# A change to a kernel

A Trainium2 kernel in raw Bass. Each change is traced through the code before it is run; then its result is given, and at the end why.

## The inputs

From the reference program:

~~~python
kernel_name = 'mk_conv_seq_d2_conv_nhwc256_87b617'
~~~

The reference program's inputs, by name, type and shape:

~~~text
x: float32 [4, 64, 64, 256]
L0_conv_norm_g: float32 [256]
L0_conv_norm_b: float32 [256]
L0_conv_in_proj_W: float32 [256, 768]
L0_conv_fwd_xproj_W: float32 [384, 64]
L0_conv_fwd_dt_W: float32 [48, 384]
L0_conv_fwd_dt_b: float32 [384]
L0_conv_fwd_A_log: float32 [384, 8]
L0_conv_fwd_D: float32 [384]
L0_conv_bwd_xproj_W: float32 [384, 64]
L0_conv_bwd_dt_W: float32 [48, 384]
L0_conv_bwd_dt_b: float32 [384]
L0_conv_bwd_A_log: float32 [384, 8]
L0_conv_bwd_D: float32 [384]
L0_conv_dw_kernel: float32 [3, 3, 1, 384]
L0_conv_pw_W: float32 [384, 384]
L0_conv_gate: float32 [384]
L0_conv_out_W: float32 [384, 256]
L0_conv_norm2_g: float32 [256]
L0_conv_norm2_b: float32 [256]
L0_conv_fuse_W1: float32 [256, 512]
L0_conv_fuse_b1: float32 [512]
L0_conv_fuse_W2: float32 [512, 256]
L0_conv_fuse_b2: float32 [256]
L1_conv_Wf: float32 [256, 32]
L1_conv_bf: float32 [32]
L1_conv_Wg: float32 [256, 32]
L1_conv_bg: float32 [32]
L1_conv_Wh: float32 [256, 256]
L1_conv_bh: float32 [256]
L1_conv_Wo: float32 [256, 256]
L1_conv_bo: float32 [256]
L1_conv_gamma: float32 [1]
~~~

## The kernel

This version passes the check below. Parts that the changes do not touch are left out, as marked.

~~~python
from contextlib import ExitStack
import concourse.bass as bass
from concourse import mybir
ALU = mybir.AluOpType
ACT = mybir.ActivationFunctionType
AX = mybir.AxisListType
F32 = mybir.dt.float32
F32R = mybir.dt.float32r
P = 128
B, H, W, C = 4, 64, 64, 256
INNER = 384
STATES = 8
RANK = 48
CK = C // 8
EPS = 1e-5
KB = C // P
CB = INNER // P
TOK = 512
TILES = B * H * W // TOK
PER_IMAGE = H * W // TOK
ROWS = TOK // W
T = 4
# ... lines 23 to 65 stand in the diff
    return tile - 1 if step in NEXT_JOBS else tile
def jobs_of(it):
    if exact(it) and it == -1:
# ... lines 69 to 72 left out
def front_job(tile, step):
    it = iteration_of(tile, step)
    return jobs_before(it) + jobs_of(it).index(step) + 1
# ... lines 76 to 79 left out
    at = jobs_of(it).index(step)
# ... lines 81 to 85 left out
    last = max(j for j in range(len(jobs)) if j % FRONT_BANKS == at)
    return jobs_before(it) - len(jobs) + last + 1, jobs[last]
def back_job(g, step):
    return len(BACK_JOBS) * g + BACK_JOBS.index(step) + 1
def emptied(g, step):
# ... lines 91 to 103 stand in the diff
    ctx = ExitStack()
    with ctx:
        def sb(name, shape, dt=F32):
            return ctx.enter_context(nc.sbuf_tensor(name, shape, dt))
        def sem(name):
            return ctx.enter_context(nc.semaphore(name))
        gamma_sb = keep["gamma"]
        ident, ones = keep["ident"], keep["ones"]
        in_w = [sb(f"in_w{i}", [P, KB, 2 * INNER], F32R) for i in range(2)]
        xproj_w = [sb(f"xproj_w{i}", [P, KB, P], F32R) for i in range(2)]
        dt_w = sb("dt_w", [P, INNER])
        pw_w = sb("pw_w", [P, CB, INNER])
        out_w = sb("out_w", [P, CB, C])
        w1 = sb("w1", [P, KB, 2 * C])
        w2 = sb("w2", [P, 2 * KB, C])
# ... lines 119 to 129 stand in the diff
        mix = sb("mix", [P, 4, CB])
        fg_bias = sb("fg_bias", [P, 1])
# ... lines 132 to 138 stand in the diff
        b2_bc = sb("b2_bc", [P, C])
        res_bc = keep["res_bc"]
        xf = sb("xf", [P, T + 1, C])
# ... lines 142 to 145 left out
        xnt = [sb(f"xnt{i}", [P, KB, 2, TOK // 2 + W], F32R) for i in range(2)]
        xp = sb("xp", [P, CB, ROWS + 2, W + 2])
        proj_sb = sb("proj_sb", [P, TOK])
# ... lines 149 to 182 stand in the diff
        stats1_ok = sem("stats1_ok")
        std1_ok = sem("std1_ok")
        front_full = sem("front_full")
# ... lines 186 to 198 stand in the diff
        stats2_ok = sem("stats2_ok")
        std2_ok = sem("std2_ok")
        bias2_ok = sem("bias2_ok")
        back_full = sem("back_full")
# ... lines 203 to 205 left out
        fg_ok = sem("fg_ok")
        v_high = sem("v_high")
        fg_stored = sem("fg_stored")
        v_stored = sem("v_stored")
# ... lines 210 to 221 left out
        def iterations(eng, body, after=2):
# ... lines 223 to 272 left out
        def _(pe):
            def turn(out, in_):
                return pe.transpose(out, in_, ident[:, :])
            def front(step, f, par):
# ... lines 277 to 330 left out
                elif kind == "pw":
                    if i == "0":
                        pe.wait_ge(front_out, front_job(f, "conv2"))
                    for cb in range(CB):
# ... lines 335 to 350 stand in the diff
                    return
                kind, i = step[:-1], int(step[-1])
                at = BACK_JOBS.index(step)
# ... lines 354 to 398 left out
                elif kind == "fg":
                    if i == 0:
                        pe.wait_ge(back_act, emptied(g, "x1t1")[1])
# ... lines 402 to 404 left out
                elif kind == "v":
                    for t in range(2):
                        for kb in range(KB):
                            t4 = 2 * i + t
# ... lines 409 to 435 stand in the diff
                        else:
                            front(step, tile, 1 - par if where == "next" else par)
            iterations(pe, body)
        @block.scalar
        def _(act):
            def front(step, f, par):
                if step == "ln1_std":
                    act.wait_ge(stats1_ok, 5 * f + 2)
                    nc.scalar.activation(std1[:, :, :], mv1[:, :, 1:2], ACT.Sqrt, bias=eps[:, :]).then_inc(std1_ok, 1)
# ... lines 445 to 449 left out
                act.wait_ge(front_full, front_job(f, job))
# ... lines 451 to 453 left out
                elif job == "xnth":
                    last = nc.scalar.activation(xnt[0][:, :, :, TOK // 2:], bank[:, 0:KB * P].rearrange(
                        "p (kb h n) -> p kb h n", kb=KB, h=2), ACT.Copy)
                elif job.startswith("inx"):
# ... lines 458 to 465 stand in the diff
                    last = nc.scalar.activation(xp[:, cb, dr * (ROWS + 1), 1:W + 1], bank[:, TOK // 2:TOK // 2 + W],
                                                ACT.Identity, scale=edge[:, bass.ds(2 * f + dr, 1)],
                                                bias=halo_bias[:, dr, cb:cb + 1])
                elif job == "proj":
                    last = nc.scalar.activation(proj_sb[:, :], bank[:, :], ACT.Identity, bias=proj_bias[:, :])
                elif job == "bct":
                    if not (exact(f) and f < 2):
                        act.wait_ge(state_ok, TILE_OPS * (f - 1))
                    src = bank[:, :].rearrange("p (t d r) -> p t d r", t=T, d=2)[:, :, :, RANK:RANK + 2 * STATES]
                    last = nc.scalar.activation(bc[:, par, :, :, :], src, ACT.Copy)
# ... lines 476 to 486 stand in the diff
                        act.wait_ge(back_dve, emptied(f - 1, f"yt{cb}")[1])
                    for dr in range(2):
                        src = xp[:, cb, 1 + dr:dr + ROWS:2, 1:W + 1].rearrange("p wr (wc dc) -> p dc wr wc", dc=2)
# ... lines 490 to 493 left out
                    last = nc.scalar.activation(q_sb[:, cb, :], bank[:, :], ACT.Silu,
                                                bias=in_bias[:, CB + cb:CB + cb + 1])
                elif job.startswith("pw"):
# ... lines 497 to 508 stand in the diff
                    act.wait_ge(stats2_ok, 5 * g + 2)
                    nc.scalar.activation(std2[:, :, :], mv2[:, :, 1:2], ACT.Sqrt, bias=eps[:, :]).then_inc(std2_ok, 1)
# ... lines 511 to 515 left out
                act.wait_ge(back_full, back_job(g, step))
                if step.startswith("h2t"):
                    nc.scalar.activation(xt[:, i, :], bank[:, :], ACT.Identity, scale=col[:, g2_c[i]:g2_c[i] + 1],
                                         bias=col[:, b2_c[i]:b2_c[i] + 1]).then_inc(back_act, 1)
                elif step.startswith("w1"):
                    nc.scalar.activation(hid[:, i, :], bank[:, :], ACT.Gelu,
                                         bias=col[:, fb1_c[i]:fb1_c[i] + 1]).then_inc(back_act, 1)
                elif step.startswith("x1t"):
                    nc.scalar.activation(xt[:, i, :], bank[:, :], ACT.Copy).then_inc(back_act, 1)
# ... lines 525 to 559 stand in the diff
                        else:
                            front(step, tile, 1 - par if where == "next" else par)
            iterations(act, body)
# ... lines 563 to 594 stand in the diff
            def norm_step(what, tile, x_in, out, n, stats, mv, std, shift, ok, std_ok):
                base = 5 * tile
                if what == "stats":
# ... lines 598 to 607 left out
                elif what == "shift":
                    dve.wait_ge(ok, base + 3)
                    last = nc.vector.scalar_tensor_tensor(shift[:, :, :], mv[:, :, 0:1], -1.0, std[:, :, :],
# ... lines 611 to 616 stand in the diff
                last.then_inc(ok, 1)
            def front(step, f, par):
                if step.startswith("ln1") and step != "ln1_std":
                    if step == "ln1_stats":
                        dve.wait_ge(x_loaded, 96 * (f + 1))
                        if not (exact(f) and f == 0):
                            dve.wait_ge(front_out, front_job(f - 1, "inx5"))
# ... lines 624 to 652 left out
            def back(step, g, par):
# ... lines 654 to 674 left out
                if step.startswith("yt"):
                    if i == 0:
                        dve.wait_ge(r_ok, CB * g + CB)
                    nc.vector.scalar_tensor_tensor(y_ch[:, i, :], bank[:, :], mix[:, 0, i:i + 1], r_sb[:, i, :],
                                                   ALU.mult, ALU.add).then_inc(y_half, 1)
                    dve.wait_ge(y_half, CB * g + i + 1)
                    nc.vector.tensor_tensor(y_ch[:, i, :], y_ch[:, i, :], q_sb[:, i, :],
                                            ALU.mult).then_inc(back_dve, 1)
                else:
                    half = xb[:, 2 * i:2 * i + 2, :].rearrange("p t c -> p (t c)")
                    if step == "out0":
                        dve.wait_ge(xb_loaded, 16 * T * (g + 1))
# ... lines 687 to 765 stand in the diff
                        due += late
                    for step, tile, where in sum(due, []):
                        if where == "back":
                            back(step, tile, 1 - par)
                        else:
                            front(step, tile, 1 - par if where == "next" else par)
            iterations(dve, body)
def prepare(nc, w, m):
    ctx = ExitStack()
    with ctx:
        def sem(name):
            return ctx.enter_context(nc.semaphore(name))
# ... lines 778 to 792 stand in the diff
        dve_ok = sem("dve_ok")
        pe_ok = sem("pe_ok")
        split_done, split_done_dve = sem("split_done"), sem("split_done_dve")
        def channels(v):
            return v.rearrange("(b p) -> p b", p=P)
        def rows(v):
            return v.rearrange("(b p) n -> p b n", p=P)
        loads = [
            (in_raw, rows(w["in_proj_W"])),
            (m["pw_w"][:, :, :], rows(w["pw_W"])), (m["out_w"][:, :, :], rows(w["out_W"])),
            (m["w1"][:, :, :], rows(w["fuse_W1"])), (m["w2"][:, :, :], rows(w["fuse_W2"])),
            (xproj_raw[:, :, 0:64], rows(w["fwd_xproj_W"])), (xproj_raw[:, :, 64:128], rows(w["bwd_xproj_W"])),
            (m["dt_w"][0:RANK, :], w["fwd_dt_W"]), (m["dt_w"][64:64 + RANK, :], w["bwd_dt_W"]),
# ... lines 806 to 809 left out
        for i, (weight, bias) in enumerate((("Wf", "bf"), ("Wg", "bg"))):
            loads.append((m["fg_w"][:, :, i * CK:(i + 1) * CK], rows(w[weight])))
# ... lines 812 to 823 stand in the diff
        n_loads = len(loads) + len(vectors)
        with nc.Block() as block:
            @block.sync
            def _(sp):
                for dst, src in loads:
# ... lines 829 to 839 stand in the diff
                pool.wait_ge(built, 2)
                nc.gpsimd.affine_select(out=ident[:, :], in_=ident[:, :], compare_op=ALU.not_equal, fill=1.0,
                                        base=0, pattern=[[-1, P]], channel_multiplier=1).then_inc(built, 1)
                nc.gpsimd.memset(m["edge"][:, 0:2 * TILES:2 * PER_IMAGE], 0.0)
                nc.gpsimd.memset(m["edge"][:, 2 * PER_IMAGE - 1:2 * TILES:2 * PER_IMAGE], 0.0).then_inc(built, 1)
            @block.scalar
            def _(act):
# ... lines 847 to 854 stand in the diff
                pe.wait_ge(loaded, 16 * n_loads)
                for jb in range(KB):
                    for cb in range(KB):
                        mm = pe.transpose(ps[0][:, (jb * KB + cb) * P:(jb * KB + cb + 1) * P],
                                          wh[:, cb, jb * P:(jb + 1) * P], ident[:, :])
                mm.then_inc(pe_ok, 1)
# ... lines 861 to 887 left out
                mm.then_inc(pe_ok, 1)
            @block.vector
# ... lines 890 to 902 stand in the diff
                for jb in range(KB):
# ... lines 904 to 907 left out
                nc.vector.tensor_copy(m["in_bias"][:, :], psB[0][:, 0:2 * CB])
                nc.vector.tensor_copy(in_gt[:, 0:2, :], psD[0][:, :].rearrange("p (cb n) -> p cb n", cb=2))
                nc.vector.tensor_copy(in_gt[:, 2, :], psD[1][:, 0:KB * P]).then_inc(split_done, 1)
                dve.wait_ge(pe_ok, 4)
# ... lines 912 to 918 stand in the diff
                    for tap in range(9):
# ... lines 920 to 926 stand in the diff
                dve.wait_ge(dve_ok, 2)
                nc.vector.tensor_tensor(mix[:, 2, :], mix[:, 3, :], mix[:, 0, :], ALU.mult)
                dve.wait_ge(pe_ok, 2)
                nc.vector.tensor_copy(m["value_w"][:, :, :].rearrange("p b c -> p (b c)"), ps[1][:, :])
                nc.vector.tensor_tensor(bo_bc, bo_bc, ps[2][:, 0:C], ALU.add).then_inc(dve_ok, 1)
                dve.wait_ge(dve_ok, 3)
                nc.vector.tensor_scalar(m["res_bc"][:, :], bo_bc, m["gamma_sb"][:, 0:1], None,
                                        ALU.mult).then_inc(dve_ok, 1)
# ... lines 935 to 943 left out
    ctx = ExitStack()
    with ctx:
        def sb(name, shape, dt=F32):
            return ctx.enter_context(nc.sbuf_tensor(name, shape, dt))
        def ps(name):
            return ctx.enter_context(nc.psum_tensor(name, [P, 512], F32))
        def sem(name):
            return ctx.enter_context(nc.semaphore(name))
        ident, ones, gamma_sb = keep["ident"], keep["ones"], keep["gamma"]
# ... lines 953 to 980 left out
        exp_ok = sem("exp_ok")
# ... lines 982 to 1199 left out
def build(nc, x, w, out):
# ... lines 1201 to 1204 left out
    with ExitStack() as ctx:
        keep = {
            "ident": ctx.enter_context(nc.sbuf_tensor("ident", [P, P], F32)),
            "ones": ctx.enter_context(nc.sbuf_tensor("ones", [P, P], F32)),
            "gamma": ctx.enter_context(nc.sbuf_tensor("gamma_sb", [P, 1], F32)),
            "res_bc": ctx.enter_context(nc.sbuf_tensor("res_bc", [P, C], F32)),
# ... lines 1211 to 1233 left out
~~~

## The check

Each version is built for the chip and then run in the instruction-level simulator with its race detector on. The run must end, and the outputs must be finite and agree with the reference within bounds. A version can fail by a data race, a semaphore race, a deadlock, NaN or inf, wrong values, a read of memory that it has not written, or a refusal by the build. The simulator fills memory that was never written with NaN and refuses most reads of bytes that still belong to an earlier tile. The race detector takes semaphore waits and drains, with what follows from them, as order. Queue order serves between TensorE's matmuls and transposes, except in the row-tile case below; on another engine it does not order a compute instruction's write after an earlier compute instruction's read, whatever the distance. It also counts as data races, when nothing orders them, two engines on one PSUM bank and 32-partition quadrant, reads included; two matmuls from different row tiles of one tiling mode into one bank and quadrant; and two Pool instructions in which different Q7 cores both read or both write the same 16 partitions, the cores being counted from each operand's start partition. A wait on an engine's compute instruction covers its earlier compute instructions. Most reads of SBUF or PSUM bytes last written under another tensor's name are refused, padding included.

## Change 1, to the kernel above

~~~diff
--- before.py
+++ after.py
@@ -23,43 +23,61 @@
 SPLIT = 3 * CK
 TICKS = 48
 OWN = {
-    0: ["dtb0"], 1: ["dtb1"], 2: ["dtb2"], 5: ["z0"], 6: ["z1"], 8: ["z2", "conv0a"], 10: ["conv0b"],
-    11: ["conv0c"], 12: ["utb0"], 13: ["conv1a"], 14: ["utb1"], 15: ["conv1b"], 16: ["utb2"], 17: ["conv1c"],
-    18: ["utb3"], 19: ["conv2a"], 20: ["conv2b"], 21: ["conv2c"], 27: ["pw0"], 29: ["pw1"], 30: ["pw2"],
+    5: ["dtb0"], 6: ["z0", "dtb1"], 7: ["z1", "dtb2"], 8: ["z2", "dtb3", "conv0a"], 10: ["conv0b"],
+    11: ["conv0c", "umb0", "umb1"], 13: ["conv1a"], 14: ["umb2", "umb3"], 15: ["conv1b"], 17: ["conv1c"],
+    19: ["conv2a"], 20: ["conv2b"], 21: ["conv2c"], 27: ["pw0"], 28: ["pw1"], 29: ["pw2"],
 }
 NEXT = {
     10: ["ln1_stats"], 11: ["ln1_mean"], 14: ["ln1_std"], 15: ["ln1_rstd"], 16: ["ln1_shift"],
-    17: ["ln1_norm"], 21: ["xnt0"], 22: ["xnt1"], 23: ["xnth"], 26: ["proj"], 28: ["bct"],
-    29: ["gd_mul", "inx0"], 31: ["inx1", "gd_sum"], 32: ["inx2"], 33: ["inx3"], 34: ["inx4"], 35: ["inx5"],
-    36: ["dtf0"], 37: ["dtf1"], 38: ["dtf2"], 42: ["utf0"], 43: ["utf1"], 44: ["utf2"], 45: ["utf3"],
+    17: ["ln1_norm"], 21: ["xnt0"], 22: ["xnt1"], 23: ["xnth"], 25: ["proj"], 27: ["bct"],
+    28: ["gd_mul"], 30: ["inx0", "inx1", "gd_sum"], 31: ["inx2", "inx3"], 32: ["xk0", "inx4"], 33: ["inx5", "xk1"],
+    34: ["dtf0"], 35: ["dtf1", "xk2"], 36: ["dtf2"], 37: ["dtf3"],
+    42: ["umf0", "umf1"], 45: ["umf2", "umf3"],
 }
 BACK = {
     2: ["yt0"], 4: ["yt1"], 6: ["yt2"], 9: ["out0"], 10: ["out1"], 11: ["ln2_stats"], 12: ["ln2_mean"],
     14: ["ln2_std"], 15: ["ln2_rstd"], 16: ["ln2_shift"], 17: ["ln2_norm"], 21: ["h2t0"], 22: ["h2t1"],
-    24: ["w10"], 25: ["w11"], 26: ["w12"], 28: ["w13"], 32: ["w20"], 34: ["w21"], 38: ["x1t0"], 39: ["x1t1"],
+    26: ["w10"], 27: ["w11"], 28: ["w12"], 29: ["w13"], 32: ["w20"], 34: ["w21"], 38: ["x1t0"], 39: ["x1t1"],
     43: ["fg0"], 44: ["v0"], 46: ["v1"],
 }
-DECAYS_AT = [3, 9, 14, 20, 26, 32, 39, 43]
+CHAINS = 2 * STATES
+SLOT = TICKS // CHAINS
+EXP_AT = {1: 1, 4: 2, 5: 3, 9: 4, 12: 5, 16: 6, 18: 7, 21: 8, 24: 9, 26: 10, 31: 11, 33: 12, 38: 13, 40: 14, 43: 15}
+EXP_FIRST = 46
+RING = 4
 def steps_in_order(*tables):
     return [s for tick in range(TICKS) for table in tables for s in table.get(tick, [])]
-NOT_PSUM = ("ln1", "ln2", "gd")
+NOT_PSUM = ("ln1", "ln2", "gd", "um")
 def psum_jobs(*tables):
     return [s.removesuffix("c") for s in steps_in_order(*tables)
             if not s.startswith(NOT_PSUM) and not (s.startswith("conv") and s[-1] in "ab")]
 NEXT_JOBS, OWN_JOBS, FRONT_JOBS = psum_jobs(NEXT), psum_jobs(OWN), psum_jobs(OWN, NEXT)
 BACK_JOBS = psum_jobs(BACK)
 LAG = 1
-FRONT_BANKS, BACK_BANKS, DECAY_BANKS = 3, 2, 3
+FRONT_BANKS, BACK_BANKS, STATE_BANKS = 3, 2, 3
 BY_DVE = ("yt", "out", "w2", "v")
 SPLIT_JOBS = 3
-PAIR_OPS = [["p1a"], ["p1b", "s1a"], ["s1b", "p2a", "y1a"], ["p2b", "s2a", "y1b"], ["p3a", "s2b", "y2a"],
-            ["p3b", "y3a", "y2b", "y3b"]]
-PAIR_LIST = [op for tick in PAIR_OPS for op in tick]
-PAIRS = STATES // 2
-FIRST_OPS = 2
-DIR_OPS = PAIRS * len(PAIR_LIST) + FIRST_OPS
-TILE_OPS = 2 * DIR_OPS
-FILLS = 6
+FIRST_HALF = ["p1", "s1", "y1", "p2"]
+SECOND_HALF = ["s2", "y2", "p3", "y3"]
+def slot_ops(q):
+    ops = []
+    for i in range(4):
+        ops.append((q, FIRST_HALF[i]))
+        if q == 0 and i < 2:
+            ops.append((0, f"e{i}"))
+        if q > 0:
+            ops.append((q - 1, SECOND_HALF[i]))
+    if q == STATES + 1:
+        ops += [(1, "e0"), (1, "e1")]
+    if q == CHAINS - 1:
+        ops += [(q, op) for op in SECOND_HALF]
+    return ops
+TILE_LIST = [op for q in range(CHAINS) for op in slot_ops(q)]
+TILE_OPS = len(TILE_LIST)
+def part_of_slot(q, j):
+    ops = slot_ops(q)
+    cut = [len(ops) * i // SLOT for i in range(SLOT + 1)]
+    return ops[cut[j]:cut[j + 1]]
 def exact(k):
     return isinstance(k, int)
 def iteration_of(tile, step):
@@ -91,13 +109,12 @@
     dve = step.startswith(BY_DVE)
     same = [s for s in BACK_JOBS if s.startswith(BY_DVE) == dve]
     return dve, len(same) * g + same.index(step) + 1
-def state_op(k, d, pair, op):
-    at = PAIR_LIST.index(op) + 1
-    if pair > 0:
-        at += FIRST_OPS
-    else:
-        at += (PAIR_LIST.index(op) >= 1) + (PAIR_LIST.index(op) >= 3)
-    return TILE_OPS * k + DIR_OPS * d + pair * len(PAIR_LIST) + at
+def state_op(k, q, op):
+    return TILE_OPS * k + TILE_LIST.index((q, op)) + 1
+def chain_done(k, q, op):
+    return state_op(k, q, op) if q >= 0 else state_op(k - 1, q + CHAINS, op)
+def multiplied(f, d, t):
+    return 2 * T * f + T * d + t + 1
 def token_of(d, j):
     return j if d == 0 else T - 1 - j
 def layer0(nc, keep, x, w, f_d, g_d, v_d, xres_d):
@@ -119,11 +136,10 @@
         fg_w = sb("fg_w", [P, KB, 2 * CK])
         value_w = sb("value_w", [P, KB, C])
         conv_w = sb("conv_w", [P, CB, 9, P])
-        n_cols = 4 * KB + 5 * CB + 4 + KB
+        n_cols = 4 * KB + 3 * CB + 4 + KB
         col = sb("col", [P, n_cols])
         at = iter(range(n_cols))
         g1_c, b1_c, g2_c, b2_c = ([next(at) for _ in range(KB)] for _ in range(4))
-        dtb_c = [[next(at) for _ in range(CB)] for _ in range(2)]
         df_c, db_c, gate_c = ([next(at) for _ in range(CB)] for _ in range(3))
         fb1_c = [next(at) for _ in range(4)]
         bh_c = [next(at) for _ in range(KB)]
@@ -132,7 +148,9 @@
         in_bias = sb("in_bias", [P, 2 * CB])
         proj_bias = sb("proj_bias", [P, 1])
         halo_bias = sb("halo_bias", [P, 2, CB])
-        decay = sb("decay", [P, CB, 2, STATES])
+        rates = sb("rates", [P, 2, STATES, INNER])
+        dtb_row = sb("dtb_row", [2, 2, INNER], F32R)
+        two = sb("two", [2, P], F32R)
         taps = sb("taps", [P, CB, 9])
         eps = sb("eps", [P, 1])
         edge = sb("edge", [P, 2 * TILES])
@@ -149,34 +167,36 @@
         bc = sb("bc", [P, 2, T, 2, 2 * STATES])
         bcm = sb("bcm", [P, 2, 2, 2, STATES])
         direct = sb("direct", [P, 2, 2, 2, 1])
-        dt = sb("dt", [P, 2, CB, TOK])
-        ut = sb("ut", [P, CB, TOK])
+        dt = sb("dt", [P, 2, T, INNER])
+        x_win = sb("x_win", [P, T, INNER])
         u = sb("u", [P, 2, T, INNER])
         gel = sb("gel", [P, 2, TOK])
         q_sb = sb("q_sb", [P, CB, TOK])
         r_sb = sb("r_sb", [P, CB, TOK])
-        dec = sb("dec", [P, 2, 2, CB, 3, P])
-        p_st = sb("p_st", [P, 2, INNER])
-        s_st = sb("s_st", [P, 2, INNER])
+        dec = sb("dec", [P, RING, T - 1, INNER])
         y_tok = sb("y_tok", [P, 2, T, INNER])
         y_ch = sb("y_ch", [P, CB, TOK])
         conv_sb = y_ch
+        x_ch = y_ch
         xb = sb("xb", [P, T, C])
         stats2 = sb("stats2", [P, T, 6])
         mv2 = sb("mv2", [P, T, 2])
         std2 = sb("std2", [P, T, 1])
         shift2 = sb("shift2", [P, T, 1])
-        h2 = sb("h2", [P, T, C])
         xt = sb("xt", [P, KB, TOK])
         hid = sb("hid", [P, 2 * KB, TOK])
-        fg_raw = sb("fg_raw", [P, TOK])
+        h2 = hid[:, 0:2, :].rearrange("p i (t c) -> p (i t) c", t=2)
+        v_st = hid[:, :, :].bitcast(F32R).rearrange("p (i t) c -> p i t c", i=2)
+        fg_raw = gel[:, 0, :]
         fg_hi = sb("fg_hi", [P, TOK], F32R)
         fg_lo = sb("fg_lo", [P, TOK], F32R)
-        v_st = sb("v_st", [P, 2, 2, 2 * C], F32R)
         psF = [ctx.enter_context(nc.psum_tensor(f"psF{i}", [P, 512], F32)) for i in range(FRONT_BANKS)]
         psB = [ctx.enter_context(nc.psum_tensor(f"psB{i}", [P, 512], F32)) for i in range(BACK_BANKS)]
-        psD = [ctx.enter_context(nc.psum_tensor(f"psD{i}", [P, 512], F32)) for i in range(DECAY_BANKS)]
+        psS = [ctx.enter_context(nc.psum_tensor(f"psS{i}", [P, 512], F32)) for i in range(STATE_BANKS)]
+        rates_loaded = sem("rates_loaded")
         prepare(nc, w, locals())
+        def state(q):
+            return psS[q % STATE_BANKS][:, 0:INNER] if q < CHAINS - 1 else dec[:, q % RING, 0, :]
         x_tok = x.rearrange("b (j wr dr) (wc dc) c -> (b j) dr dc wr wc c", wr=ROWS // 2, dr=2, dc=2)
         x_row = x.rearrange("b h w c -> (b h) w c")
         x_loaded = sem("x_loaded")
@@ -186,13 +206,14 @@
         front_out = sem("front_out")
         split_ok = sem("split_ok")
         halo_ok = sem("halo_ok")
+        rates_ok = sem("rates_ok")
         u_mul = sem("u_mul")
+        arg_ok = sem("arg_ok")
         direct_ok = sem("direct_ok")
         skip_ok = sem("skip_ok")
         gel_ok = sem("gel_ok")
         r_ok = sem("r_ok")
-        dec_ok = sem("dec_ok")
-        dec_full = sem("dec_full")
+        exp_ok = sem("exp_ok")
         state_ok = sem("state_ok")
         y_half = sem("y_half")
         xb_loaded = sem("xb_loaded")
@@ -335,16 +356,15 @@
                         mm = pe.matmul(bank[:, :], pw_w[:, cb, int(i) * P:int(i) * P + P], conv_sb[:, cb, :],
                                        start=cb == 0, stop=cb == CB - 1)
                 elif step.startswith("dt"):
-                    d, cb = "fb".index(step[2]), int(step[3])
+                    d, t = "fb".index(step[2]), int(step[3])
                     r0 = 64 * d
-                    mm = pe.matmul(bank[:, :], dt_w[r0:r0 + RANK, cb * P:(cb + 1) * P],
-                                   proj_sb[r0:r0 + RANK, :], start=True, stop=True)
-                elif step.startswith("ut"):
-                    d, t = "fb".index(step[2]), int(step[3])
-                    if t == 0:
-                        pe.wait_ge(u_mul, 6 * f + 3 * (d + 1))
-                    for cb in range(CB):
-                        mm = turn(bank[:, cb * P:(cb + 1) * P], ut[:, cb, t * P:(t + 1) * P])
+                    pe.matmul(bank[:, 0:INNER], proj_sb[r0:r0 + RANK, t * P:(t + 1) * P],
+                              dt_w[r0:r0 + RANK, :], start=True, stop=False)
+                    mm = pe.matmul(bank[:, 0:INNER], two[:, :], dtb_row[:, d, :], start=False, stop=True)
+                elif kind == "xk":
+                    pe.wait_ge(front_out, front_job(f, f"inx{2 * int(i) + 1}"))
+                    for t in range(T):
+                        mm = turn(bank[:, t * P:(t + 1) * P], x_ch[:, int(i), t * P:(t + 1) * P])
                 mm.then_inc(front_full, 1)
             def back(step, g, par):
                 if step.startswith(NOT_PSUM):
@@ -409,27 +429,8 @@
                             mm = pe.matmul(bank[:, t * C:(t + 1) * C], xt[:, kb, t4 * P:(t4 + 1) * P],
                                            value_w[:, kb, :], start=kb == 0, stop=kb == KB - 1)
                 mm.then_inc(back_full, 1)
-            def turn_decays(k, par, pair8, j):
-                d, pair, n = pair8 // PAIRS, pair8 % PAIRS, j % 2
-                step = j // 2
-                q = 2 * PAIRS * k + pair8
-                pe.wait_ge(dec_ok, 2 * CB * q + CB * (n + 1))
-                ops = ["p1a", "p1b", "p2a", "p2b", "p3a", "p3b"]
-                if j >= DECAY_BANKS:
-                    pe.wait_ge(state_ok, state_op(k, d, pair, ops[j - DECAY_BANKS]))
-                elif pair8 > 0:
-                    b8 = pair8 - 1
-                    pe.wait_ge(state_ok, state_op(k, b8 // PAIRS, b8 % PAIRS, ops[j - DECAY_BANKS]))
-                elif not (exact(k) and k == 0):
-                    pe.wait_ge(state_ok, state_op(k - 1, 1, PAIRS - 1, ops[j - DECAY_BANKS]))
-                slot = step if d == 0 else 2 - step
-                for cb in range(CB):
-                    mm = turn(psD[j % DECAY_BANKS][:, cb * P:(cb + 1) * P], dec[:, pair8 % 2, n, cb, slot, :])
-                mm.then_inc(dec_full, 1)
             def body(k, par, part):
                 for tick, todo in ticks(k, part):
-                    if part not in ("front", "back"):
-                        turn_decays(k, par, tick // 6, tick % 6)
                     for step, tile, where in todo:
                         if where == "back":
                             back(step, tile, 1 - par)
@@ -458,8 +459,8 @@
                     cb, dr = int(job[-1]) // 2, int(job[-1]) % 2
                     if job == "inx0":
                         act.wait_ge(halo_ok, f + 1)
-                        if not (exact(f) and f == 0):
-                            act.wait_ge(u_mul, 6 * f)
+                    nc.scalar.activation(x_ch[:, cb, dr * 256:(dr + 1) * 256], bank[:, 0:TOK // 2], ACT.Identity,
+                                         bias=in_bias[:, cb:cb + 1])
                     dst = xp[:, cb, 1 + dr:dr + ROWS:2, 1:W + 1].rearrange("p wr (wc dc) -> p dc wr wc", dc=2)
                     nc.scalar.activation(dst, bank[:, 0:TOK // 2].rearrange(
                         "p (dc wr wc) -> p dc wr wc", dc=2, wr=ROWS // 2), ACT.Identity, bias=in_bias[:, cb:cb + 1])
@@ -476,11 +477,11 @@
                 elif job.startswith("conv"):
                     last = nc.scalar.activation(conv_sb[:, int(job[-1]), :], bank[:, :], ACT.Copy)
                 elif job.startswith("dt"):
-                    d, cb = "fb".index(job[2]), int(job[3])
-                    if not (exact(f) and f == 0):
-                        act.wait_ge(u_mul, 6 * (f - 1) + 3 * (d + 1))
-                    last = nc.scalar.activation(dt[:, d, cb, :], bank[:, :], ACT.Silu,
-                                                bias=col[:, dtb_c[d][cb]:dtb_c[d][cb] + 1])
+                    d, t = "fb".index(job[2]), int(job[3])
+                    if t == 0 and not (exact(f) and f == 0):
+                        act.wait_ge(u_mul, multiplied(f - 1, d, T - 1))
+                        act.wait_ge(arg_ok, CHAINS * (f - 1) + STATES * (d + 1))
+                    last = nc.scalar.activation(dt[:, d, t, :], bank[:, 0:INNER], ACT.Silu)
                 elif job.startswith("z"):
                     cb = int(job[-1])
                     if not (exact(f) and f == 0):
@@ -497,12 +498,15 @@
                     cb = int(job[-1])
                     if not (exact(f) and f == 0 and cb < 2):
                         act.wait_ge(r_ok, CB * f + cb - 1)
+                    if cb == 0 and not (exact(f) and f < 2):
+                        act.wait_ge(fg_ok, f - 1)
                     last = nc.scalar.activation(gel[:, cb % 2, :], bank[:, :], ACT.Gelu)
-                elif job.startswith("ut"):
-                    d, t = "fb".index(job[2]), int(job[3])
-                    if t == 0 and not (exact(f) and f == 0):
-                        act.wait_ge(state_ok, TILE_OPS * (f - 1) + DIR_OPS * (d + 1))
-                    last = nc.scalar.activation(u[:, d, t, :], bank[:, 0:INNER], ACT.Copy)
+                elif job.startswith("xk"):
+                    if job == "xk0" and not (exact(f) and f == 0):
+                        act.wait_ge(u_mul, multiplied(f - 1, 1, T - 1))
+                    i = int(job[-1])
+                    last = nc.scalar.activation(x_win[:, :, i * P:(i + 1) * P],
+                                                bank[:, :].rearrange("p (t c) -> p t c", t=T), ACT.Copy)
                 last.then_inc(front_out, 1)
             def back(step, g, par):
                 if step == "ln2_std":
@@ -525,35 +529,34 @@
                 elif step == "fg0":
                     if not (exact(g) and g == 0):
                         act.wait_ge(fg_stored, 96 * g)
+                    act.wait_ge(r_ok, CB * TILES if exact(g) and g == TILES - 1 else CB * (g + 2))
                     nc.scalar.activation(fg_raw[0:2 * CK, :], bank[0:2 * CK, :], ACT.Identity,
                                          bias=fg_bias[0:2 * CK, :]).then_inc(back_act, 1)
                     act.wait_ge(back_act, emptied(g, step)[1])
                     nc.scalar.activation(fg_hi[0:2 * CK, :], fg_raw[0:2 * CK, :], ACT.Copy).then_inc(fg_high, 1)
                 elif step.startswith("v"):
-                    if i == 0 and not (exact(g) and g == 0):
-                        act.wait_ge(v_stored, 32 * g)
                     nc.scalar.activation(v_st[:, i, :, 0:C], bank[:, :].rearrange("p (t c) -> p t c", t=2),
                                          ACT.Copy).then_inc(v_high, 1)
-            def decays(k, pair8):
-                q = 2 * PAIRS * k + pair8
-                d, pair = pair8 // PAIRS % 2, pair8 % PAIRS
-                f = k + pair8 // (2 * PAIRS)
-                act.wait_ge(front_out, front_job(f, f"dt{'fb'[d]}2"))
-                if not (exact(k) and 2 * PAIRS * k + pair8 < 2):
-                    act.wait_ge(dec_full, FILLS * (q - 1))
-                first = 1 - d
-                for n in range(2):
-                    for cb in range(CB):
-                        nc.scalar.activation(dec[:, pair8 % 2, n, cb, :, :],
-                                             dt[:, d, cb, first * P:(first + 3) * P].rearrange("p (t w) -> p t w", t=3),
-                                             ACT.Exp, scale=decay[:, cb, d, 2 * pair + n:2 * pair + n + 1]
-                                             ).then_inc(dec_ok, 1)
+            def turn_rates():
+                for d, raw in enumerate((y_tok, u)):
+                    act.wait_ge(rates_loaded, 16 * (d + 1))
+                    src = raw[:, :, :, :].rearrange("p a t c -> p (a t c)").rearrange("p (c n) -> p n c", n=STATES)
+                    nc.scalar.activation(rates[:, d, :, :], src, ACT.Exp).then_inc(rates_ok, 1)
+            def decays(k, q):
+                act.wait_ge(arg_ok, CHAINS * k + q + 1)
+                if q < CHAINS - 1 and not (exact(k) and k == 0 and q < STATE_BANKS):
+                    act.wait_ge(state_ok, chain_done(k, q - STATE_BANKS if q >= STATE_BANKS else q - STATE_BANKS - 1, "y3"))
+                nc.scalar.activation(state(q), dec[:, q % RING, 0, :], ACT.Exp, scale=-1.0).then_inc(exp_ok, 1)
+                nc.scalar.activation(dec[:, q % RING, 1:, :], dec[:, q % RING, 1:, :], ACT.Exp,
+                                     scale=-1.0).then_inc(exp_ok, 1)
             def body(k, par, part):
                 for tick, todo in ticks(k, part):
-                    if tick in DECAYS_AT and part != "back":
-                        slot = DECAYS_AT.index(tick)
-                        if slot == 2 * PAIRS - 1 if part == "front" else part != "tail" or slot < 2 * PAIRS - 1:
-                            decays(k, slot + 1)
+                    if exact(k) and k == -1 and tick == 30:
+                        turn_rates()
+                    if tick in EXP_AT and part not in ("front", "back"):
+                        decays(k, EXP_AT[tick])
+                    if tick == EXP_FIRST and part not in ("tail", "back"):
+                        decays(k + 1, 0)
                     for step, tile, where in todo:
                         if where == "back":
                             back(step, tile, 1 - par)
@@ -563,32 +566,39 @@
         @block.gpsimd
         def _(pool):
             def multiply(f, step):
-                d, cb = "fb".index(step[2]), int(step[3])
-                pool.wait_ge(front_out, front_job(f, step))
-                if d == 1:
-                    pool.wait_ge(front_full, front_job(f, "utf3"))
-                elif not (exact(f) and f == 0):
-                    pool.wait_ge(front_full, front_job(f - 1, "utb3"))
-                if d == 0 and cb == 0:
-                    pool.wait_ge(front_out, front_job(f, "inx5"))
-                for dr in range(2):
-                    src = xp[:, cb, 1 + dr:dr + ROWS:2, 1:W + 1].rearrange("p wr (wc dc) -> p dc wr wc", dc=2)
-                    half = slice(dr * 256, (dr + 1) * 256)
-                    last = nc.gpsimd.tensor_tensor(
-                        ut[:, cb, half].rearrange("p (dc wr wc) -> p dc wr wc", dc=2, wr=ROWS // 2),
-                        dt[:, d, cb, half].rearrange("p (dc wr wc) -> p dc wr wc", dc=2, wr=ROWS // 2),
-                        src, ALU.mult)
-                last.then_inc(u_mul, 1)
+                d, t = "fb".index(step[2]), int(step[3])
+                pool.wait_ge(front_out, front_job(f, "dtf3" if d == 0 else "dtb3"))
+                if t == 0 and not (exact(f) and f == 0):
+                    pool.wait_ge(state_ok, state_op(f - 1, STATES * (d + 1) - 1, "y3"))
+                    if d == 1:
+                        pool.wait_ge(state_ok, TILE_OPS * f)
+                nc.gpsimd.tensor_tensor(u[:, d, t, :], dt[:, d, t, :], x_win[:, t, :], ALU.mult).then_inc(u_mul, 1)
+            def exponents(k, q):
+                d, n = q // STATES, q % STATES
+                pool.wait_ge(front_out, front_job(k, f"dt{'fb'[d]}3"))
+                if not (exact(k) and k == 0 and q < RING):
+                    pool.wait_ge(state_ok, chain_done(k, q - RING, "p3" if q != RING - 1 else "y3"))
+                for j in range(1, T):
+                    last = nc.gpsimd.tensor_tensor(dec[:, q % RING, j - 1, :], dt[:, d, token_of(d, j), :],
+                                                   rates[:, d, n, :], ALU.mult)
+                last.then_inc(arg_ok, 1)
             def body(k, par, part):
                 for tick, todo in ticks(k, part):
                     for step, tile, where in todo:
-                        if step.startswith("dt"):
+                        if step.startswith("um"):
                             multiply(tile, step)
                         elif step == "ln2_norm":
                             pool.wait_ge(stats2_ok, 5 * tile + 5)
                             for t in range(T):
                                 last = nc.gpsimd.tensor_tensor(xb[:, t, :], xb[:, t, :], b2_bc[:, :], ALU.add)
                             last.then_inc(bias2_ok, 1)
+                    if tick % SLOT == 0:
+                        q = tick // SLOT + 2
+                        if q < CHAINS and part not in ("front", "back"):
+                            exponents(k, q)
+                        elif q >= CHAINS and part not in ("tail", "back"):
+                            exponents(k + 1, q - CHAINS)
+            pool.wait_ge(rates_ok, 2)
             iterations(pool, body)
         @block.vector
         def _(dve):
@@ -611,6 +621,8 @@
                                                           ALU.mult, ALU.mult)
                 elif what == "norm":
                     dve.wait_ge(ok, base + 4)
+                    if out is h2 and not (exact(tile) and tile == 0):
+                        dve.wait_ge(v_stored, 32 * tile)
                     for i in range(n):
                         last = nc.vector.tensor_scalar(out[:, i, :], x_in[:, i, :], std[:, i, :], shift[:, i, :],
                                                        ALU.mult, ALU.add)
@@ -687,79 +699,72 @@
                     elif step == "w20":
                         dve.wait_ge(bias2_ok, g + 1)
                     nc.vector.tensor_tensor(half, bank[:, :], half, ALU.add).then_inc(back_dve, 1)
-            def states(k, par, pair8, j):
-                d, pair = pair8 // PAIRS, pair8 % PAIRS
-                def scalar(step, n, what):
-                    at = 2 * pair + n + (STATES if what == "c" else 0)
-                    return bc[:, par, token_of(d, step), d, at:at + 1]
-                def done(op):
-                    dve.wait_ge(state_ok, state_op(k, d, pair, op))
-                def y_before(op):
-                    if op[2] == "b":
-                        done(op[:2] + "a")
-                    elif pair > 0:
-                        dve.wait_ge(state_ok, state_op(k, d, pair - 1, op[:2] + "b"))
-                    elif d == 1:
-                        dve.wait_ge(state_ok, state_op(k, 0, PAIRS - 1, "y3b"))
-                def direct_term(j2):
-                    t = token_of(d, 3 * j2)
-                    coef = direct[:, par, t // 3, d, :]
+            def states(k, par, slot, j):
+                def scalar(q, t, what):
+                    at = q % STATES + (STATES if what == "c" else 0)
+                    return bc[:, par, t, q // STATES, at:at + 1]
+                def done(q, op):
+                    dve.wait_ge(state_ok, state_op(k, q, op))
+                def y_before(q, step):
+                    if q % STATES > 0:
+                        done(q - 1, f"y{step}")
+                    elif step == T - 1:
+                        done(q // STATES, "e1")
+                    elif q > 0:
+                        done(q - 1, f"y{T - 1 - step}")
+                def own_term(d, at):
+                    t = token_of(d, (T - 1) * at)
+                    coef = direct[:, par, t // (T - 1), d, :]
+                    dve.wait_ge(u_mul, multiplied(k, d, T - 1))
                     if d == 0:
                         nc.vector.tensor_scalar(y_tok[:, par, t, :], u[:, d, t, :], coef, None,
                                                 ALU.mult).then_inc(state_ok, 1)
                     else:
+                        done(STATES - 1, "y3") if at == 0 else done(0, "e0")
                         nc.vector.scalar_tensor_tensor(y_tok[:, par, t, :], u[:, d, t, :], coef, y_tok[:, par, t, :],
                                                        ALU.mult, ALU.add).then_inc(state_ok, 1)
-                for op in PAIR_OPS[j]:
-                    step, n = int(op[1]), "ab".index(op[2])
-                    p_t, s_t = p_st[:, n, :], s_st[:, n, :]
-                    if op[0] == "p":
-                        fill = FILLS * (2 * PAIRS * k + pair8) + j + 1
-                        if pair == 0 and op == "p1a":
-                            dve.wait_ge(front_out, front_job(k, f"ut{'fb'[d]}3"))
-                            if d == 0:
-                                dve.wait_ge(direct_ok, 2 * k + 2)
-                                if not (exact(k) and k < 2):
-                                    dve.wait_ge(back_full, back_job(k - 2, "yt2"))
-                        if step > 1:
-                            done(f"s{step - 1}{op[2]}")
-                        elif pair8 > 0:
-                            b8 = pair8 - 1
-                            dve.wait_ge(state_ok, state_op(k, b8 // PAIRS, b8 % PAIRS, f"y3{op[2]}"))
-                        elif not (exact(k) and k == 0):
-                            dve.wait_ge(state_ok, state_op(k - 1, 1, PAIRS - 1, f"y3{op[2]}"))
-                        dve.wait_ge(dec_full, fill)
-                        dec_ps = psD[j % DECAY_BANKS][:, 0:INNER]
-                        if step == 1:
-                            nc.vector.scalar_tensor_tensor(p_t, u[:, d, token_of(d, 0), :], scalar(0, n, "b"), dec_ps,
-                                                           ALU.mult, ALU.mult).then_inc(state_ok, 1)
-                        else:
-                            nc.vector.tensor_tensor(p_t, s_t, dec_ps, ALU.mult).then_inc(state_ok, 1)
-                    elif op[0] == "s":
-                        done(f"p{step}{op[2]}" if step == 1 else f"y1{op[2]}")
-                        nc.vector.scalar_tensor_tensor(s_t, u[:, d, token_of(d, step), :], scalar(step, n, "b"), p_t,
+                for q, op in part_of_slot(slot, j):
+                    kind, step = op[0], int(op[1])
+                    if kind == "e":
+                        own_term(q, step)
+                        continue
+                    d, s_t = q // STATES, state(q)
+                    t = token_of(d, step)
+                    if op == "p1":
+                        if q == 0:
+                            dve.wait_ge(direct_ok, 2 * k + 2)
+                            if not (exact(k) and k < 2):
+                                dve.wait_ge(back_full, back_job(k - 2, "yt2"))
+                        if q % STATES == 0:
+                            dve.wait_ge(u_mul, multiplied(k, d, T - 1))
+                        dve.wait_ge(exp_ok, 2 * (CHAINS * k + q) + 1)
+                        t0 = token_of(d, 0)
+                        nc.vector.scalar_tensor_tensor(s_t, u[:, d, t0, :], scalar(q, t0, "b"), s_t,
+                                                       ALU.mult, ALU.mult).then_inc(state_ok, 1)
+                    elif kind == "p":
+                        done(q, f"y{step - 1}")
+                        if step == 2:
+                            dve.wait_ge(exp_ok, 2 * (CHAINS * k + q) + 2)
+                        nc.vector.tensor_tensor(s_t, s_t, dec[:, q % RING, step - 1, :],
+                                                ALU.mult).then_inc(state_ok, 1)
+                    elif kind == "s":
+                        done(q, f"p{step}")
+                        nc.vector.scalar_tensor_tensor(s_t, u[:, d, t, :], scalar(q, t, "b"), s_t,
                                                        ALU.mult, ALU.add).then_inc(state_ok, 1)
                     else:
-                        y_t = y_tok[:, par, token_of(d, step), :]
-                        src = s_t if step < 3 else p_t
-                        done(f"s{step}{op[2]}" if step < 3 else f"p3{op[2]}")
-                        if op[2] == "a" and pair == 0 and d == 0 and step < 3:
-                            nc.vector.tensor_scalar(y_t, src, scalar(step, n, "c"), None, ALU.mult).then_inc(state_ok, 1)
+                        y_t = y_tok[:, par, t, :]
+                        done(q, f"s{step}" if step < T - 1 else f"p{step}")
+                        if q == 0 and step < T - 1:
+                            nc.vector.tensor_scalar(y_t, s_t, scalar(q, t, "c"), None, ALU.mult).then_inc(state_ok, 1)
                         else:
-                            y_before(op)
-                            nc.vector.scalar_tensor_tensor(y_t, src, scalar(step, n, "c"), y_t,
+                            y_before(q, step)
+                            nc.vector.scalar_tensor_tensor(y_t, s_t, scalar(q, t, "c"), y_t,
                                                            ALU.mult, ALU.add).then_inc(state_ok, 1)
-                    if pair == 0 and op == "p1a":
-                        if d == 1:
-                            dve.wait_ge(state_ok, state_op(k, 0, PAIRS - 1, "y3b"))
-                        direct_term(0)
-                    if pair == 0 and op == "s1a":
-                        direct_term(1)
             def body(k, par, part):
                 late = []
                 for tick, todo in ticks(k, part):
                     if part not in ("front", "back"):
-                        states(k, par, tick // 6, tick % 6)
+                        states(k, par, tick // SLOT, tick % SLOT)
                     late.append(todo)
                     due = [late.pop(0)] if len(late) > LAG else []
                     if tick == TICKS - 1:
@@ -778,15 +783,15 @@
         wh, wo, wh_t = (m["hid"][:, i, :].rearrange("p (b c) -> p b c", b=KB) for i in range(3))
         bh_rep = m["hid"][:, 3, 0:KB * P].rearrange("p (b c) -> p b c", b=KB)
         bo_bc = m["hid"][:, 3, KB * P:KB * P + C]
-        a_log = m["y_ch"][:, 0, 0:CB * 2 * STATES].rearrange("p (cb d n) -> p cb d n", cb=CB, d=2)
         in_raw = m["r_sb"][:, :, :].rearrange("p cb n -> p (cb n)").rearrange("p (kb n) -> p kb n", kb=KB)
         in_g = m["q_sb"][:, :, :].rearrange("p cb n -> p (cb n)").rearrange("p (kb n) -> p kb n", kb=KB)
-        in_gt = m["ut"][:, :, 0:KB * P]
+        in_gt = m["x_win"][:, 0:CB, 0:KB * P]
         xproj_raw = m["xt"][:, 0, 0:CB * P].rearrange("p (cb n) -> p cb n", cb=CB)
         xproj_g = m["xt"][:, 1, 0:KB * P].rearrange("p (kb n) -> p kb n", kb=KB)
         col, mix = m["col"], m["mix"]
+        dtb_raw = m["gel"][0:2, :, 0:INNER]
         ident, ones = m["ident"], m["ones"]
-        ps, psB, psD = m["psF"], m["psB"], m["psD"]
+        ps, psB, psD = m["psF"], m["psB"], m["psS"]
         loaded = sem("loaded")
         built = sem("built")
         act_ok = sem("act_ok")
@@ -812,12 +817,12 @@
             loads.append((m["fg_bias"][i * CK:(i + 1) * CK, 0:1], w[bias].rearrange("(p o) -> p o", o=1)))
         vectors = []
         for c, v in ((m["g1_c"], w["norm_g"]), (m["b1_c"], w["norm_b"]), (m["g2_c"], w["norm2_g"]),
-                     (m["b2_c"], w["norm2_b"]), (m["dtb_c"][0], w["fwd_dt_b"]), (m["dtb_c"][1], w["bwd_dt_b"]),
+                     (m["b2_c"], w["norm2_b"]),
                      (m["df_c"], w["fwd_D"]), (m["db_c"], w["bwd_D"]), (m["gate_c"], w["gate"]),
                      (m["fb1_c"], w["fuse_b1"]), (m["bh_c"], w["bh"])):
             vectors.append((col[:, c[0]:c[-1] + 1], channels(v)))
-        for d, v in enumerate((w["fwd_A_log"], w["bwd_A_log"])):
-            loads.append((a_log[:, :, d, :], rows(v)))
+        for d, v in enumerate((w["fwd_dt_b"], w["bwd_dt_b"])):
+            loads.append((dtb_raw[:, d, :], v.partition_broadcast(2)))
         dw = w["dw_kernel"].rearrange("kh kw o (cb p) -> cb p (kh kw o)", p=P)
         for cb in range(CB):
             vectors.append((m["taps"][:, cb, :], dw[cb]))
@@ -829,11 +834,15 @@
                     sp.dma_start(dst, src).then_inc(loaded, 16)
                 for dst, src in vectors:
                     sp.dma_start(dst, src, allow_slow_non_contiguous=True).then_inc(loaded, 16)
+                for raw, v in ((m["y_tok"], w["fwd_A_log"]), (m["u"], w["bwd_A_log"])):
+                    sp.dma_start(raw[:, :, :, :].rearrange("p a t c -> p (a t c)"),
+                                 v.rearrange("c n -> (c n)").partition_broadcast(P)).then_inc(m["rates_loaded"], 16)
                 sp.wait_ge(loaded, 16 * n_loads)
             @block.gpsimd
             def _(pool):
                 nc.gpsimd.memset(ident[:, :], 0.0).then_inc(built, 1)
                 nc.gpsimd.memset(ones[:, :], 1.0)
+                nc.gpsimd.memset(m["two"][:, :].bitcast(F32), 1.0)
                 nc.gpsimd.memset(m["eps"][:, :], EPS)
                 nc.gpsimd.memset(m["edge"][:, :], 1.0)
                 nc.gpsimd.memset(m["xp"][:, :, :, :], 0.0).then_inc(built, 1)
@@ -847,8 +856,7 @@
                 act.wait_ge(loaded, 16 * n_loads)
                 g0, g1 = m["gate_c"][0], m["gate_c"][-1] + 1
                 nc.scalar.activation(mix[:, 0, :], col[:, g0:g1], ACT.Sigmoid)
-                nc.scalar.activation(mix[:, 1, :], col[:, g0:g1], ACT.Sigmoid, scale=-1.0)
-                nc.scalar.activation(a_log[:, :, :, :], a_log[:, :, :, :], ACT.Exp).then_inc(act_ok, 1)
+                nc.scalar.activation(mix[:, 1, :], col[:, g0:g1], ACT.Sigmoid, scale=-1.0).then_inc(act_ok, 1)
             @block.tensor
             def _(pe):
                 pe.wait_ge(built, 4)
@@ -890,13 +898,23 @@
             def _(dve):
                 dve.wait_ge(loaded, 16 * n_loads)
                 dve.wait_ge(built, 4)
+                nc.vector.tensor_copy(m["dtb_row"][:, :, :], dtb_raw[:, :, :]).then_inc(split_done_dve, 1)
+                dve.wait_ge(split_done_dve, 1)
+                nc.vector.tensor_tensor(dtb_raw[:, :, :], dtb_raw[:, :, :], m["dtb_row"][:, :, :].bitcast(F32),
+                                        ALU.subtract).then_inc(split_done_dve, 1)
+                dve.wait_ge(split_done_dve, 2)
+                nc.vector.tensor_scalar(dtb_raw[:, :, :], dtb_raw[:, :, :], ident[0:2, 1:2], None,
+                                        ALU.mult).then_inc(split_done_dve, 1)
+                dve.wait_ge(split_done_dve, 3)
+                nc.vector.scalar_tensor_tensor(m["dtb_row"][:, :, :], m["dtb_row"][:, :, :].bitcast(F32), ident[0:2, 0:1],
+                                               dtb_raw[:, :, :], ALU.mult, ALU.add)
                 for kb in range(KB):
                     c = m["g1_c"][kb]
                     last = nc.vector.tensor_scalar(in_g[:, kb, :], in_raw[:, kb, :], col[:, c:c + 1], None, ALU.mult)
                 last.then_inc(split_done, 1)
                 dve.wait_ge(split_done, 1)
                 nc.vector.tensor_copy(m["in_w"][0][:, :, :], in_g).then_inc(split_done_dve, 1)
-                dve.wait_ge(split_done_dve, 1)
+                dve.wait_ge(split_done_dve, 4)
                 nc.vector.tensor_tensor(m["in_w"][1][:, :, :], in_g, m["in_w"][0][:, :, :].bitcast(F32), ALU.subtract)
                 dve.wait_ge(pe_ok, 1)
                 nc.vector.tensor_copy(wh_t[:, :, :].rearrange("p b c -> p (b c)"), ps[0][:, :])
@@ -912,7 +930,7 @@
                 nc.vector.tensor_copy(m["proj_bias"][:, :], psD[2][:, 0:1])
                 xproj_ps = psB[1][:, 0:KB * P].rearrange("p (kb n) -> p kb n", kb=KB)
                 nc.vector.tensor_copy(m["xproj_w"][0][:, :, :], xproj_ps).then_inc(split_done_dve, 1)
-                dve.wait_ge(split_done_dve, 2)
+                dve.wait_ge(split_done_dve, 5)
                 nc.vector.tensor_tensor(m["xproj_w"][1][:, :, :], xproj_ps, m["xproj_w"][0][:, :, :].bitcast(F32),
                                         ALU.subtract)
                 for cb in range(CB):
@@ -920,7 +938,6 @@
                         nc.vector.tensor_scalar(m["conv_w"][:, cb, tap, :], ident[:, :],
                                                 m["taps"][:, cb, tap:tap + 1], None, ALU.mult)
                 dve.wait_ge(act_ok, 1)
-                nc.vector.tensor_scalar(m["decay"][:, :, :, :], a_log[:, :, :, :], -1.0, None, ALU.mult)
                 nc.vector.tensor_scalar(mix[:, 0, :], mix[:, 0, :], 0.5, None, ALU.mult)
                 f0, b0 = m["df_c"][0], m["db_c"][0]
                 nc.vector.tensor_tensor(mix[:, 3, :], col[:, f0:f0 + CB], col[:, b0:b0 + CB], ALU.add).then_inc(dve_ok, 1)
~~~

### Trace

1. Hunks in diff order.
 - Tables: ticks for `dt*`, `um*`, `xk*`; `CHAINS` = 16, `SLOT` = 3, `slot_ops`, `TILE_LIST`.
 - `state_op`, `chain_done`, `multiplied` replace the pair arithmetic.
 - Buffers: `rates`, `dtb_row`, `two`, `x_win` are new; `dt`, `dec` change shape; `h2` and `v_st` become views of `hid`, `fg_raw` of `gel`, `x_ch` of `y_ch`; `psD` becomes `psS`.
 - Semaphores: `rates_loaded`, `rates_ok`, `arg_ok`, `exp_ok` replace `dec_ok`, `dec_full`.
 - TensorE: `dt` is token-major plus a K=2 bias matmul; `xk` is new; `turn_decays` is gone.
 - ScalarE: `x_ch`, `dt`, `pw`, `xk`, `fg0`, `turn_rates`, `decays`.
 - Pool: `multiply`, `exponents`, a `rates_ok` wait.
 - VectorE: `h2` waits for `v_stored`; `states` is rewritten.
 - `prepare`: bias rows split in two, two broadcast DMAs of A_log.

2. Space. Added: `rates` 24576, `dtb_row` 3072, `two` 512 bytes. Removed: `p_st` and `s_st` 6144, `h2` 4096, `fg_raw` 2048, `v_st` 8192, `decay` 192, columns 24. `dec`, `dt` and `x_win` against `ut` keep their sizes. Net growth is about 7.3 KiB; the full total cannot be formed from the printed lines.

3. Bias rows. Is row 0 the high part and row 1 the remainder? `ident[0:2, 0:1]` is (1, 0) and `ident[0:2, 1:2]` is (0, 1). The last `scalar_tensor_tensor` gives hi in row 0 and lo in row 1, and each of its inputs is behind `split_done_dve` 1 to 3. The later constants 4 and 5 match the three added increments. For d = 1 the two matmuls use rows 64:112 and 0:2, a 64-row and a 32-row tile, so they are not row tiles of one tiling mode. Closed on operands and values.

4. Rate loads. Two DMAs raise `rates_loaded`, and `act.wait_ge(rates_loaded, 16 * (d + 1))` first waits for 16. Can the second DMA supply part of that 16? The Trainium skill's DMA page says that DMAs in flight sharing a semaphore can fill an intermediate count early. The lines between are printed: the sync engine waits only on `loaded`. Whether the block exit also drains these DMAs is not printed. This remains a possible race.

5. Shared storage. `h2` of tile g overwrites `v_st` of tile g-1 after `v_stored` 32·g. `w1` results overwrite `h2` after their matmuls, which follow the `h2t` transposes on TensorE. `gel[:, 0]` for `fg0` of tile g waits for `r_ok` 3·(g+2), tile g+1's three; `pw0` of tile f waits for `fg_ok` f-1, which covers tile f-2. `x_ch` is written at ticks 30 to 33, behind `front_full` after the `pw` matmuls of ticks 27 to 29. These close.

6. Ring and banks. `exponents(k, 4)` reuses ring 0 after chain 0's `p3`; q = 3 waits for chain 15's `y3`, because chain 15 keeps its state in `dec[:, 3, 0, :]`. In `decays`, q = 0, 1, 2 wait for chains 12, 13, 14 of the previous tile, whose banks mod 3 are 0, 1, 2; q = 3 waits for chain 0. The `y3` wait also covers VectorE's earlier accesses to that bank. Each p, s, y has at most one PSUM tensor input. These close.

7. Pool counts. `multiplied(f, d, t)` is 8f + 4d + t + 1, and Pool issues `umf0..3` at ticks 42 and 45 of the preceding iteration, then `umb0..3` at 11 and 14, so the counts agree. `x_win` is complete at `xk2` (tick 35), before `dtf3` (tick 37), which `multiply` waits for.

8. VectorE order, first tile. Slot 0 gives (0,p1), (0,e0), (0,s1), (0,e1), (0,y1), (0,p2): positions 1 to 6. Slots 1 to 8 have eight operations each, ending at position 70. In slot 1, (0,y3) calls `y_before(0, 3)`, which waits for (0,e1), position 4. That has passed.

9. Middle, direction change. Slot 8 interleaves (8,p1), (7,s2), (8,s1), (7,y2), (8,y1), (7,p3), (8,p2), (7,y3). Here (8,y1) needs (7,y2), which precedes it. This slot runs.

10. Slot 9. The loop emits (9,p1), (8,s2), (9,s1), (8,y2), (9,y1), (8,p3), (9,p2), (8,y3): positions 71 to 78. Only after the loop does `if q == STATES + 1: ops += [(1, "e0"), (1, "e1")]` add positions 79 and 80. Does anything in the loop part need those two? For (8,y3), `q % STATES` is 0 and `step == T - 1`, so `y_before` takes `done(q // STATES, "e1")`, that is `done(1, "e1")`.

11. Value of that wait. `state_op(0, 1, "e1")` is 80. Before (8,y3) issues, `state_ok` can reach at most 77. Every `state_ok` increment shown is in `states` or `own_term`, on VectorE itself, and the waiting instruction stands ahead of (1,e0) and (1,e1) in that queue. `part_of_slot(9, j)` cuts ten operations at 0, 3, 6, 10; (8,y3) and both e operations fall in the third part, still in that order. Could another branch avoid it? The no-accumulate branch needs `q == 0`, so it cannot. VectorE waits for its own later increment.

12. Remainder of the list. Slot 15 appends chain 15's second half; (15,y3) needs (14,y3), which precedes it. No second self-wait appears.

13. Weighing. The rate semaphore of step 4 is a possible early report, depending on how the two loads are treated. Step 11 is certain on every schedule, in tile 0, slot 9: `state_ok` stays at 77 or lower while VectorE needs 80, after which ScalarE and Pool stall behind it. The forecast is a hang.

Verdict before the run: it deadlocks (chance of passing: 3 in 100).

### Result

The version deadlocked.

~~~text
DeadlockException: Deadlock detected!
simulate(): machine quiescent with 41 timeline(s) still parked — deadlock:
  core 0 I-262: parked on SemWait { wait: SyncWait { sync_type: semaphore, id: 111, ant_name: Some("front_full"), wait_mode: sem_ge_imm, wait_value: Some(62), wait_reg: None }, receive_overhead_ns: 0 }
  core 0 I-2834: parked on SemWait { wait: SyncWait { sync_type: semaphore, id: 123, ant_name: Some("state_ok"), wait_mode: sem_ge_imm, wait_value: Some(78), wait_reg: None }, receive_overhead_ns: 8 }
  core 0 I-4301: parked on SemWait { wait: SyncWait { sync_type: semaphore, id: 123, ant_name: Some("state_ok"), wait_mode: sem_ge_imm, wait_value: Some(86), wait_reg: None }, receive_overhead_ns: 35 }
[cut]
~~~

## Trying a fix

Steps 10 and 11 found this. In the message, `state_ok` 78 is ScalarE's wait for (8,y3) in `decays(0, 11)`, and 86 is Pool's for (9,p3) in `exponents(0, 13)`. Both lie beyond the 77 at which VectorE stalls; its own wait for 80 is likely in the cut part.

~~~diff
--- before.py
+++ after.py
@@ -68,5 +68,5 @@
         if q > 0:
             ops.append((q - 1, SECOND_HALF[i]))
-    if q == STATES + 1:
+    if q == STATES:
         ops += [(1, "e0"), (1, "e1")]
     if q == CHAINS - 1:
~~~

The direct terms become positions 71 and 72, after (7,y3) at 70 and before (8,y3), now 80. (1,e0) waits for 70, (1,e1) for 2, (8,y3) for 72: all earlier. `TILE_OPS` is unchanged, every other position is derived from the list, and no space is added. The backward `u` is already awaited by (8,p1). The main risk is step 4's first wait on the semaphore of two rate loads; left-out lines add a little. Chance of passing: 72 in 100.

The patched version passed the check.

The passing run confirms that the own terms placed in slot 8 remove the hang, and that step 4's rate loads drew no objection from the check; it was not run on a chip. The patch cures the fault and adds no wait. Placing the two terms inside slot 9's loop, ahead of (8,y3), would be another place to mend. The change is kept whole.

## Why change 1 failed

An in-order engine cannot pass a wait to reach the increment it needs. That all the printed increments of `state_ok` are VectorE's comes from the code; the PSUM page of the Trainium skill calls VectorE's queue strict FIFO, so a chip would hang too. Before the change, `direct_term(0)` and `direct_term(1)` ran right after `p1a` and `s1a` of pair 0 in each direction, ahead of that direction's `y3a`.

The trace in hindsight. The forecast of a hang was right. Steps 10 and 11 decided it: the positions 71 to 78, 79 and 80 recount correctly, as do the cut at 0, 3, 6, 10 and the limit of 77. The stalls of ScalarE and Pool predicted in step 13 are two of the three waits printed. Not remarked in the trace: in the failing order (1,e1) waited only for (0,e0), position 2, and not for (8,y3), which would then have written the same token before it. In the patched version (1,e1) comes first, so (0,e0) is the right wait and (8,y3) waits for (1,e1). The doubt of step 4 rested partly on an unprinted block exit. The patched version keeps those `rates_loaded` lines, and the check raised no objection there; that settles nothing about the chip. Step 2's total stayed open, and the version was built and simulated.

To carry over. When an operation list is reordered and waits are computed from list positions, check that each wait on the engine's own semaphore names a smaller position than the waiting operation, above all at special cases such as a change of direction.
